# A change to a kernel

A Trainium2 kernel in raw Bass. Each change is traced through the code before it is run; then its result is given, and at the end why.

## The inputs

From the reference program:

~~~python
kernel_name = 'mk_cond_seq_d2_seqx_r2_dd6e07'
~~~

The reference program's inputs, by name, type and shape:

~~~text
x: float32 [8, 1024, 512]
cond_2048: float32 [8, 1024]
mask_BxS_ff1: float32 [8, 1024]
L0_cond_norm_w: float32 [512]
L0_cond_norm_b: float32 [512]
L0_cond_q_w: float32 [512, 512]
L0_cond_q_b: float32 [512]
L0_cond_k_w: float32 [512, 512]
L0_cond_k_b: float32 [512]
L0_cond_v_w: float32 [512, 512]
L0_cond_v_b: float32 [512]
L0_cond_emb_w: float32 [1024, 1024]
L0_cond_emb_b: float32 [1024]
L0_cond_sb_norm_w: float32 [512]
L0_cond_sb_norm_b: float32 [512]
L0_cond_out_w: float32 [512, 512]
L0_cond_out_b: float32 [512]
L1_cond_ln_g: float32 [512]
L1_cond_ln_b: float32 [512]
L1_cond_ada_w: float32 [1536, 1024]
L1_cond_ada_b: float32 [1536]
L1_cond_in_proj_w: float32 [2048, 512]
L1_cond_conv_w: float32 [1024, 4]
L1_cond_conv_b: float32 [1024]
L1_cond_x_proj_w: float32 [96, 1024]
L1_cond_dt_proj_w: float32 [1024, 64]
L1_cond_dt_proj_b: float32 [1024]
L1_cond_A_log: float32 [1024, 16]
L1_cond_D_param: float32 [1024]
L1_cond_out_proj_w: float32 [512, 1024]
~~~

## The kernel

This version passes the check below. Parts that the changes do not touch are left out, as marked.

~~~python
import numpy as np
from contextlib import ExitStack
import concourse.bass as bass
from concourse import mybir
from concourse.alu_op_type import AluOpType as ALU
F32 = mybir.dt.float32
F32R = mybir.dt.float32r
ACT = mybir.ActivationFunctionType
P = 128
B, T, D = 8, 1024, 512
H, HD = 16, 32
TE = 1024
DI, NS, DTR, DC = 1024, 16, 64, 4
XD = DTR + 2 * NS
NT = T // P
KD = D // P
KE = TE // P
ND = DI // P
HG = P // HD
G = D // P
TB = T // 512
DG = 2
DL = ND // DG
EPS = 1e-5
BIG = 1e6
TILES = HG * NT
HALF = NT // 2
SR = 4
M_LAG, T_LAG, A_LAG = 1, 3, 4
C_LAG = A_LAG + HALF - 1
Y_LAG = C_LAG + 1
PRO = 10
COLS = {}
# ... lines 34 to 38 left out
NPAR = _at
class Signal:
    def __init__(self, sem, per, first=0):
        self.sem, self.per, self.first = sem, per, first
    def reach(self, eng, b, n, alone=False):
        eng.wait_ge(self.sem, b * self.per + (n + self.first))
        if alone:
            eng.nop(nofuse=True)
def build(nc, x, condT, mask, params, q_w, k_w, v_w, v_b, emb_w, emb_b, out_w, out_b,
          adaT, ada_b, inT, xpT, dtT, D_row, opT, out):
    ctx = ExitStack()
    with ctx:
        def sb(name, shape):
            return ctx.enter_context(nc.sbuf_tensor(name, shape, F32))
        def sig(name, per, first=0):
            return Signal(ctx.enter_context(nc.semaphore(name)), per, first)
        b_rows = nc.dram_tensor("b_rows", (NS, T), F32).ap()
        gate_rows = nc.dram_tensor("gate_rows", (B, D), F32).ap()
        x1_keep = nc.dram_tensor("x1_keep", (P, NT * D), F32).ap()
        area_xT = sb("area_xT", [P, KD, T])
        area_w1 = sb("area_w1", [P, KD * T])
        area_w2 = sb("area_w2", [P, KD * T])
        area_u = sb("area_u", [P, ND * T])
        area_dt = sb("area_dt", [P, DL * T])
        area_h = sb("area_h", [P, 2 * DL * T])
        area_s = sb("area_s", [P, 4 * T])
        area_acc = sb("area_acc", [P, NT * DI])
        xdT = sb("xdT", [P, T])
        xT = area_xT
        X = area_u[:, 0:NT * D].rearrange("p (n d) -> p n d", n=NT)
        Y = area_u[:, NT * D:2 * NT * D].rearrange("p (n d) -> p n d", n=NT)
# ... lines 70 to 72 left out
        V = area_acc[:, 4 * T:5 * T].rearrange("p (m c) -> p m c", m=NT)
        mask_add = area_acc[:, 5 * T:6 * T]
        yT = area_acc[:, 6 * T:6 * T + 2 * P].rearrange("p (r c) -> p r c", r=2)
        q_stack = ctx.enter_context(nc.sbuf_tensor("q_stack", [P, 2, T], F32R))
        k_stack = ctx.enter_context(nc.sbuf_tensor("k_stack", [P, 2, T], F32R))
        PT = area_h[:, :].rearrange("p (r m c) -> p r m c", r=2, m=NT)
        S = area_s[:, 0:SR * T].rearrange("p (r t) -> p r t", r=SR)
# ... lines 80 to 84 left out
        wz = area_w1[:, :].rearrange("p (k c) -> p k c", k=KD)
        wp = area_w2[:, :].rearrange("p (k c) -> p k c", k=ND)
        U = area_u[:, :].rearrange("p (n t) -> p n t", n=ND)
        dT = area_dt[:, :].rearrange("p (n t) -> p n t", n=DL)
        hs = area_h[:, :].rearrange("p (r n t) -> p r n t", r=2, n=DL)
# ... lines 90 to 92 left out
        XW = T + 8
        xin = area_h[:, 0:2 * XW].rearrange("p (r t) -> p r t", r=2)
        cv = area_h[:, 2 * XW:2 * XW + 2 * T].rearrange("p (r t) -> p r t", r=2)
        dtmp = area_h[:, 0:DL * T].rearrange("p (r t) -> p r t", r=DL)
        wxp = area_h[:, 5 * T:5 * T + ND * XD].rearrange("p (k c) -> p k c", k=ND)
        D_bc = area_h[:, 6 * T:7 * T]
        sz = area_h[:, 0:2 * DI].rearrange("p (r d) -> p r d", r=2)
        ygT = area_h[:, 2 * DI:4 * DI].rearrange("p (r k c) -> p r k c", r=2, k=ND)
        res = area_h[:, 4 * DI:4 * DI + 2 * D].rearrange("p (r d) -> p r d", r=2)
        x1t = area_h[:, 4 * DI + 2 * D:4 * DI + 4 * D].rearrange("p (r d) -> p r d", r=2)
        par = sb("par", [P, NPAR])
        def col(name, i, n=1):
            at = COLS[name][0]
            return par[:, at + i:at + i + n]
        ident = sb("ident", [P, P])
        vb_bc = area_w2[:, 0:D]
        ob_bc = area_w2[:, D:2 * D]
        gate_bc = sb("gate_bc", [P, D])
        wdt = sb("wdt", [P, DI])
        C_nat = sb("C_nat", [P, NT, NS])
        negA = sb("negA", [P, ND * NS])
        gain0, shift0 = sb("gain0", [P, B * KD]), sb("shift0", [P, B * KD])
        gain1, shift1 = sb("gain1", [P, B * KD]), sb("shift1", [P, B * KD])
        stats = sb("stats", [P, NT, 6])
        mv = sb("mv", [P, NT, 2])
        rv = sb("rv", [P, NT])
        rstd = sb("rstd", [P, NT])
        nmr = sb("nmr", [P, NT])
        negmax = sb("negmax", [P, TILES])
        den = sb("den", [P, TILES])
        rden = sb("rden", [P, TILES])
        warm = sb("warm", [P, 1])
        emb_st = area_h[:, :].rearrange("p (k c) -> p k c", k=KE)
        ada_st = [area_acc[:, k * 3 * D:(k + 1) * 3 * D] if k < 5 else area_u[:, (k - 5) * 3 * D:(k - 4) * 3 * D]
                  for k in range(KE)]
        silu_c = area_dt[:, 0:KE * B].rearrange("p (k b) -> p k b", k=KE)
        condc = area_dt[:, KE * B:2 * KE * B].rearrange("p (k b) -> p k b", k=KE)
        erow = area_xT[0:B, :, :].rearrange("p k t -> p (k t)")[:, 0:5 * D]
        ebias = area_s[0:B, 0:5 * D]
# ... lines 132 to 134 left out
        ps = ctx.enter_context(nc.psum_tensor("ps", [P, 8, 512], F32))
        def banks(i, n=TB):
            return ps[:, i:i + n, :].rearrange("p a c -> p (a c)")
        s_par = sig("params_loaded", 0)
# ... lines 139 to 147 left out
        s_gate = sig("gate_stored", 0)
# ... lines 149 to 155 left out
        s_wz = sig("wz_loaded", 16)
        s_wp = sig("wp_loaded", 16)
        s_gbc = sig("gate_broadcast", 16)
        s_x1s = sig("x1_stored", 16)
        s_x1l = [sig(f"x1_tile_loaded{r}", 16 * NT // 2) for r in range(2)]
# ... lines 161 to 163 left out
        class Norm:
            def __init__(self, n):
                self.stats = sig(f"{n}_stats", NT)
                self.mv = sig(f"{n}_mean_var", NT)
                self.small = sig(f"{n}_small_steps", 3)
                self.rstd = sig(f"{n}_rstd", 1)
                self.xhat = sig(f"{n}_xhat", NT)
                self.tp = sig(f"{n}_transposed", 2 * KD)
                self.ready = sig(f"{n}_ready", 2 * KD)
# ... lines 173 to 208 left out
        s_dl = sig("dt_log", ND)
        s_dt = sig("dt_ready", ND)
        s_du = sig("dtu_ready", ND)
        UN = ND * NS
        s_dbu = sig("dbu_ready", UN, DL + 1)
        s_da = sig("da_ready", UN)
        s_h = sig("h_ready", UN, 2)
        s_ht = sig("h_transposed", DG * NS * NT, NT + 1)
        s_acc = sig("acc_added", DG * NS * NT, NT + 1)
        s_zp = sig("z_projected", NT, 1)
        s_sz = sig("silu_z_ready", NT)
        s_yg = sig("gated", NT, 1)
        s_ygt = sig("gated_transposed", NT)
        s_yge = sig("gatedT_ready", NT)
        s_o = sig("ssm_out_projected", NT, 1)
        s_og = sig("out_gated", NT, 1)
        s_oa = sig("out_ready", NT)
        block = ctx.enter_context(nc.Block())
        @block.sync
        def _(sp):
            for r in range(2):
                sp.sem_inc(s_out[r].sem, s_out[r].first)
                sp.sem_inc(s_stk[r].sem, s_stk[r].first)
            sp.dma_start(par[:, :], params).then_inc(s_par.sem, 16)
            sp.dma_start(condc, condT.rearrange("(k p) b -> p k b", p=P)).then_inc(s_par.sem, 16)
            sp.dma_start(ebias[:, 0:2 * D], emb_b.partition_broadcast(B)).then_inc(s_par.sem, 16)
            sp.dma_start(ebias[:, 2 * D:5 * D], ada_b.partition_broadcast(B)).then_inc(s_par.sem, 16)
            sp.dma_start(wdt[0:DTR, :], dtT).then_inc(s_par.sem, 16)
            for k in range(KE):
                sp.dma_start(emb_st[:, k, :], emb_w[k * P:(k + 1) * P, :]).then_inc(s_emb.sem, 16)
                sp.dma_start(ada_st[k], adaT[k * P:(k + 1) * P, :]).then_inc(s_emb.sem, 16)
            sp.wait_ge(s_erb.sem, 1)
            sp.dma_start(gate_rows, erow[:, 4 * D:5 * D]).then_inc(s_gate.sem, 16)
            sp.wait_ge(s_gate.sem, 16)
            sp.wait_ge(s_pro.sem, PRO)
            with sp.Fori(0, B) as b:
                s_o.reach(sp, b, 0, alone=True)
                with sp.Fori(0, G) as g:
                    s_qk.reach(sp, b, g * 2)
                    sp.dma_start(wq, q_w[:, bass.ds(g * P, P)].rearrange("(k p) c -> p k c", p=P)).then_inc(s_wqk.sem, 16)
                    sp.dma_start(wk, k_w[:, bass.ds(g * P, P)].rearrange("(k p) c -> p k c", p=P)).then_inc(s_wqk.sem, 16)
                    for j in range(HG):
                        s_sc.reach(sp, b, g * TILES + (j - 1) * NT)
# ... lines 252 to 260 left out
                s_vev.reach(sp, b, 2 * G)
                sp.dma_start(wx, inT[:, 0:DI].rearrange("(k p) c -> p k c", p=P)).then_inc(s_wx.sem, 16)
                s_av.reach(sp, b, G * HG * 2)
                sp.dma_start(wxp, xpT.rearrange("(k p) c -> p k c", p=P)).then_inc(s_xpd.sem, 16)
                sp.dma_start(D_bc, D_row.partition_broadcast(P)).then_inc(s_xpd.sem, 16)
                s_x1.reach(sp, b, NT)
                sp.dma_start(x1_keep, area_u[:, 0:NT * D]).then_inc(s_x1s.sem, 16)
                sp.dma_start(wz, inT[:, DI:2 * DI].rearrange("(k p) c -> p k c", p=P)).then_inc(s_wz.sem, 16)
                s_ip.reach(sp, b, ND)
                sp.dma_start(wp, opT.rearrange("(k p) c -> p k c", p=P)).then_inc(s_wp.sem, 16)
                s_xde.reach(sp, b, 1)
                sp.dma_start(b_rows, xdT[DTR:DTR + NS, :]).then_inc(s_bst.sem, 16)
                s_bst.reach(sp, b, 16, alone=True)
                for dg in range(DG):
                    with sp.Fori(0, NS // 2) as i:
                        for q in range(2):
                            s_dbu.reach(sp, b, i * (2 * DL) + DL * (dg * NS + q - 1))
                            sp.dma_start(bb[:, q, :], b_rows[bass.ds(i * 2 + q, 1), :].rearrange("a t -> (a t)")
                                         .partition_broadcast(P)).then_inc(s_bb[q].sem, 16)
                s_acc.reach(sp, b, DG * NS * NT)
                s_x1s.reach(sp, b, 16)
                for n in range(2):
                    sp.dma_start(x1t[:, n, :], x1_keep[:, n * D:(n + 1) * D]).then_inc(s_x1l[n].sem, 16)
                for n in range(NT):
                    s_oa.reach(sp, b, n + 1)
                    sp.dma_start(out[bass.ds(b, 1), n * P:(n + 1) * P, :].rearrange("a p d -> (a p) d"),
                                 res[:, n % 2, :]).then_inc(s_out[n % 2].sem, 16)
                    if n + 2 < NT:
                        sp.dma_start(x1t[:, n % 2, :], x1_keep[:, (n + 2) * D:(n + 3) * D]).then_inc(s_x1l[n % 2].sem, 16)
            for r in range(2):
                sp.wait_ge(s_out[r].sem, s_out[r].first + B * NT // 2 * 16)
        @block.gpsimd
        def _(pool):
            pool.sem_inc(s_dbu.sem, s_dbu.first)
            pool.memset(ident[:, :], 0.0).then_inc(s_ones.sem, 1)
            pool.wait_ge(s_ones.sem, 1)
            pool.memset(wdt[DTR:P, :], 0.0).then_inc(s_ones.sem, 1)
            pool.wait_ge(s_ones.sem, 2)
            pool.memset(xdT[XD:P, :], 0.0).then_inc(s_ones.sem, 1)
            pool.wait_ge(s_ones.sem, 3)
            pool.affine_select(out=ident[:, :], in_=ident[:, :], compare_op=ALU.not_equal, fill=1.0, base=0,
                               pattern=[[-1, P]], channel_multiplier=1).then_inc(s_ones.sem, 1)
            pool.wait_ge(s_pro.sem, PRO)
            pool.wait_ge(s_gate.sem, 16)
            with pool.Fori(0, B) as b:
                s_dbu.reach(pool, b, 0, alone=True)
                pool.dma_start(X, x[bass.ds(b, 1), :, :].rearrange("a (n p) d -> p (a n) d", p=P)).then_inc(s_x.sem, 16)
                s_yg.reach(pool, b, 0, alone=True)
                pool.dma_start(mask_add, mask[bass.ds(b, 1), :].rearrange("a t -> (a t)").partition_broadcast(P)
                             ).then_inc(s_mask.sem, 16)
                s_zp.reach(pool, b, 0, alone=True)
                pool.dma_start(wv, v_w.rearrange("(k p) c -> p k c", p=P)).then_inc(s_wvo.sem, 16)
                pool.dma_start(wo, out_w.rearrange("(k p) c -> p k c", p=P)).then_inc(s_wvo.sem, 16)
                s_o.reach(pool, b, 0, alone=True)
                pool.dma_start(vb_bc, v_b.partition_broadcast(P)).then_inc(s_wvo.sem, 16)
                pool.dma_start(ob_bc, out_b.partition_broadcast(P)).then_inc(s_wvo.sem, 16)
                s_og.reach(pool, b, 0, alone=True)
                pool.dma_start(gate_bc[:, :], gate_rows[bass.ds(b, 1), :].rearrange("a t -> (a t)").partition_broadcast(P)
                             ).then_inc(s_gbc.sem, 16)
                s_wvo.reach(pool, b, 64)
                for n in range(NT):
                    n0.xhat.reach(pool, b, NT)
                    pool.tensor_tensor(X[:, n, :], X[:, n, :], ob_bc[:, :], ALU.add).then_inc(s_xob.sem, 1)
                for dg in range(DG):
                    for dl in range(DL):
                        n = dg * DL + dl
                        s_dt.reach(pool, b, n + 1)
                        if n == 0:
                            s_ut.reach(pool, b, NT)
                        pool.tensor_tensor(U[:, n, :], U[:, n, :], dT[:, dl, :], ALU.mult).then_inc(s_du.sem, 1)
                    with pool.Fori(0, NS // 2) as i:
                        for q in range(2):
                            for dl in range(DL):
                                k = (dg * NS + q) * DL + dl
                                if q == 0:
                                    s_du.reach(pool, b, dg * DL + dl + 1)
                                if dl == 0:
                                    s_bb[q].reach(pool, b, i * 16 + 16 * (dg * NS // 2 + 1))
                                s_h.reach(pool, b, i * (2 * DL) + k - 1)
                                pool.tensor_tensor(dbu[:, dl % 2, :], U[:, dg * DL + dl, :], bb[:, q, :], ALU.mult
                                                   ).then_inc(s_dbu.sem, 1)
        @block.scalar
        def _(act):
            act.wait_ge(s_par.sem, 16 * 5)
            nc.scalar.activation(silu_c, condc, ACT.Silu).then_inc(s_silc.sem, 1)
            nc.scalar.activation(negA[:, :], col("alog", 0, ND * NS), ACT.Exp).then_inc(s_ea.sem, 1)
            def norm_act(N, b, gains, shifts, func):
                N.small.reach(act, b, 2)
                nc.scalar.activation(rstd[:, :], rv[:, :], ACT.Sqrt).then_inc(N.rstd.sem, 1)
                for hf in range(2):
                    for k in range(KD):
                        N.tp.reach(act, b, hf * KD + k + 1, alone=True)
                        nc.scalar.activation(xT[:, k, hf * 512:(hf + 1) * 512], ps[:, hf * KD + k, :], func,
                                             scale=gains(k), bias=shifts(k)).then_inc(N.ready.sem, 1)
            act.wait_ge(s_pro.sem, PRO)
            with act.Fori(0, B) as b:
                norm_act(n0, b, lambda k: col("nw", k), lambda k: col("nb", k), ACT.Identity)
                nc.scalar.activation(warm[:, :], negA[:, 0:1], ACT.Exp).then_inc(s_warm.sem, 1)
                with act.Fori(0, G) as g:
                    for i, (part, name) in enumerate(((q_part, "qb"), (k_part, "kb"))):
                        s_qk.reach(act, b, g * 2 + i + 1, alone=True)
                        if i == 0:
                            for r in range(2):
                                s_stk[r].reach(act, b, g * 256, alone=True)
                        nc.scalar.activation(part[0].bitcast(F32R), banks(2 * i), ACT.Identity,
                                             bias=par[:, bass.ds(g + COLS[name][0], 1)]).then_inc(s_hi.sem, 1)
                    for s in range(M_LAG, TILES + T_LAG):
                        t = s - M_LAG
# ... lines 369 to 373 left out
                        if t >= 0:
# ... lines 375 to 383 left out
                            nc.scalar.activation(PT[:, (t // HALF) % 2, HALF:NT, c * P:(c + 1) * P],
                                                 ps[:, 5, :].rearrange("p (m c) -> p m c", m=HALF),
                                                 ACT.Copy).then_inc(s_pa.sem, 1)
                norm_act(n1, b, lambda k: gain0[:, bass.ds(b * KD + k, 1)], lambda k: shift0[:, bass.ds(b * KD + k, 1)],
                         ACT.Silu)
# ... lines 389 to 391 left out
                for n in range(ND + 1):
                    if n < ND:
# ... lines 394 to 400 left out
                        nc.scalar.activation(cv[:, n % 2, :], banks(2 * (n % 4)), ACT.Identity,
                                             scale=col("cw", n * DC + DC - 1), bias=col("cb", n)).then_inc(s_c0.sem, 1)
                    m = n - 1
                    if m >= 0:
                        if m == 0:
                            s_x1s.reach(act, b, 16)
                        s_cv.reach(act, b, (DC - 1) * (m + 1))
                        nc.scalar.activation(U[:, m, :], cv[:, m % 2, :], ACT.Silu).then_inc(s_u.sem, 1)
                s_xd.reach(act, b, 1)
                nc.scalar.activation(xdT[0:XD, :], banks(0)[0:XD, :], ACT.Copy).then_inc(s_xde.sem, 1)
                for dg in range(DG):
                    for dl in range(DL):
                        s_dm.reach(act, b, dg * DL + dl + 1)
                        nc.scalar.activation(dtmp[:, dl, :], dtmp[:, dl, :], ACT.Exp).then_inc(s_de.sem, 1)
                    for dl in range(DL):
                        s_de.reach(act, b, dg * DL + dl + 1)
                        nc.scalar.activation(dtmp[:, dl, :], dtmp[:, dl, :], ACT.Ln, bias=1.0).then_inc(s_dl.sem, 1)
                    nc.scalar.activation(warm[:, :], negA[:, 0:1], ACT.Exp).then_inc(s_warm.sem, 1)
                    s_dt.reach(act, b, (dg + 1) * DL, alone=True)
                    with act.Fori(0, NS // 2) as i:
                        for q in range(2):
                            for dl in range(DL):
                                k = (dg * NS + q) * DL + dl
                                s_h.reach(act, b, i * (2 * DL) + k - 1, alone=True)
                                nc.scalar.activation(banks(2 * (dl % 2)), dT[:, dl, :], ACT.Exp,
                                                     scale=negA[:, bass.ds(i * 2 + ((dg * DL + dl) * NS + q), 1)]
                                                     ).then_inc(s_da.sem, 1)
                for s in range(NT + 1):
                    if s < NT:
                        s_zp.reach(act, b, s + 1)
                        if s >= 2:
                            s_yg.reach(act, b, s - 1)
                        elif s == 0:
                            s_acc.reach(act, b, DG * NS * NT)
                        nc.scalar.activation(sz[:, s % 2, :], banks(2 * (s % 2)), ACT.Silu).then_inc(s_sz.sem, 1)
                    t = s - 1
                    if t >= 0:
                        s_ygt.reach(act, b, t + 1)
                        if t >= 2:
                            s_o.reach(act, b, t - 1)
                        nc.scalar.activation(ygT[:, t % 2, :, :].rearrange("p k c -> p (k c)"), banks(4), ACT.Copy
                                             ).then_inc(s_yge.sem, 1)
        @block.vector
        def _(dve):
            v = nc.vector
            dve.sem_inc(s_h.sem, s_h.first)
            dve.sem_inc(s_acc.sem, s_acc.first)
            dve.sem_inc(s_yg.sem, s_yg.first)
            dve.sem_inc(s_og.sem, s_og.first)
            dve.wait_ge(s_er.sem, 1)
# ... lines 451 to 455 left out
            for scale_i, shift_i, w, bb_, gain, shift in ((0, 1, "sw", "sb", gain0, shift0), (3, 2, "lg", "lb", gain1, shift1)):
                def by_b(a):
                    return a[:, :].rearrange("p (b k) -> p k b", k=KD)
                def chan(name):
                    return col(name, 0, KD).unsqueeze(2).to_broadcast([P, KD, B])
                v.tensor_scalar_add(one_plus, ecol[:, scale_i], 1.0).then_inc(s_pro.sem, 1)
                dve.wait_ge(s_pro.sem, at + 1)
                v.tensor_tensor(by_b(gain), one_plus, chan(w), ALU.mult).then_inc(s_pro.sem, 1)
                v.tensor_tensor(prod, one_plus, chan(bb_), ALU.mult).then_inc(s_pro.sem, 1)
                dve.wait_ge(s_pro.sem, at + 3)
                v.tensor_tensor(by_b(shift), prod, ecol[:, shift_i], ALU.add).then_inc(s_pro.sem, 1)
                dve.wait_ge(s_pro.sem, at + 4)
                at += 4
            dve.wait_ge(s_ea.sem, 1)
            v.tensor_scalar_mul(negA[:, :], negA[:, :], -1.0).then_inc(s_pro.sem, 1)
            assert at + 1 == PRO
            dve.wait_ge(s_pro.sem, PRO)
            def norm_dve(N, b, src, arrived):
                for n in range(NT):
                    arrived(n)
# ... lines 476 to 484 left out
                v.scalar_tensor_tensor(out=nmr[:, :], in0=mv[:, :, 0], scalar=-1.0, in1=rstd[:, :],
                                       op0=ALU.mult, op1=ALU.mult).then_inc(N.small.sem, 1)
                N.small.reach(dve, b, 3)
                for n in range(NT):
                    v.tensor_scalar(xhat[:, n, :], src[:, n, :], rstd[:, n:n + 1], nmr[:, n:n + 1],
                                    ALU.mult, ALU.add).then_inc(N.xhat.sem, 1)
            with dve.Fori(0, B) as b:
                norm_dve(n0, b, X, lambda n: s_x.reach(dve, b, 16) if n == 0 else None)
                s_mask.reach(dve, b, 16)
                v.tensor_scalar(mask_add, mask_add, -1.0, BIG, ALU.add, ALU.mult).then_inc(s_madd.sem, 1)
                s_madd.reach(dve, b, 1)
                s_wvo.reach(dve, b, 64, alone=True)
                with dve.Fori(0, G) as g:
# ... lines 498 to 507 left out
                    v.tensor_tensor(V, V, par[:, bass.ds(b * NT + COLS["mask"][0], NT)].unsqueeze(2)
                                    .to_broadcast([P, NT, P]), ALU.mult).then_inc(s_vev.sem, 1)
                    for s in range(M_LAG, TILES + Y_LAG):
                        t = s - M_LAG
# ... lines 512 to 562 left out
                for n in range(ND):
                    s_c0.reach(dve, b, n + 1)
                    for i in range(DC - 1):
                        if i:
                            s_cv.reach(dve, b, (DC - 1) * n + i)
                        v.scalar_tensor_tensor(out=cv[:, n % 2, :], in0=xin[:, n % 2, i:i + T],
                                               scalar=col("cw", n * DC + i), in1=cv[:, n % 2, :],
                                               op0=ALU.mult, op1=ALU.add).then_inc(s_cv.sem, 1)
                s_ct.reach(dve, b, 1)
                v.tensor_copy(C_nat[:, :, :], banks(2).rearrange("p (n c) -> p n c", n=NT)[:, :, DTR + NS:XD]
                              ).then_inc(s_cn.sem, 1)
                s_xpd.reach(dve, b, 32)
                for n in range(NT):
                    s_ut.reach(dve, b, n + 1)
                    v.tensor_tensor(acc[:, n, :], banks(4 + 2 * (n % 2)), D_bc[:, :], ALU.mult).then_inc(s_ai.sem, 1)
                s_ai.reach(dve, b, NT)
                s_cn.reach(dve, b, 1)
                for dg in range(DG):
# ... lines 581 to 587 left out
                    for dl in range(DL):
                        n = dg * DL + dl
                        s_dl.reach(dve, b, n + 1)
                        v.scalar_tensor_tensor(out=dT[:, dl, :], in0=banks(2 * dl), scalar=col("dtb", n),
                                               in1=dtmp[:, dl, :], op0=ALU.add, op1=ALU.max).then_inc(s_dt.sem, 1)
                    s_dt.reach(dve, b, (dg + 1) * DL, alone=True)
                    def scan(r, q, dl):
                        k = (dg * NS + r) * DL + dl
                        s_da.reach(dve, b, k + 1)
                        s_dbu.reach(dve, b, k + 1)
                        if dl == 0:
                            s_ht.reach(dve, b, NT * (dg * NS + r - 1))
                        v.tensor_tensor_scan(out=hs[:, q, dl, :], data0=banks(2 * (dl % 2)), data1=dbu[:, dl % 2, :],
                                             initial=0.0, op0=ALU.mult, op1=ALU.add).then_inc(s_h.sem, 1)
                    def add(r, n):
                        k = (dg * NS + r) * NT + n
                        s_ht.reach(dve, b, k + 1)
                        s_acc.reach(dve, b, k + 1 - NT)
                        part = acc[:, n, dg * 512:(dg + 1) * 512]
                        c_col = C_nat[:, n, r:r + 1] if isinstance(r, int) else C_nat[:, n, bass.ds(r, 1)]
                        v.scalar_tensor_tensor(out=part, in0=ps[:, 4 + n % 4, :], scalar=c_col, in1=part,
                                               op0=ALU.mult, op1=ALU.add).then_inc(s_acc.sem, 1)
                    def scan_and_add(r, q):
                        for dl in range(DL):
                            scan(r, q, dl)
                            add(r - 1, 2 * dl)
                            add(r - 1, 2 * dl + 1)
# ... lines 615 to 624 left out
                for s in range(NT + 2):
                    if s < NT:
                        s_sz.reach(dve, b, s + 1)
                        v.tensor_tensor(acc[:, s, :], acc[:, s, :], sz[:, s % 2, :], ALU.mult).then_inc(s_yg.sem, 1)
                    t = s - 2
                    if t >= 0:
                        s_o.reach(dve, b, t + 1)
                        if t >= 2:
                            s_out[t % 2].reach(dve, b, 16 * (t // 2))
                        v.tensor_tensor(res[:, t % 2, :], ps[:, 6 + t % 2, :], gate_bc[:, :], ALU.mult
                                        ).then_inc(s_og.sem, 1)
                        s_og.reach(dve, b, t + 1)
                        s_x1l[t % 2].reach(dve, b, 16 * (t // 2 + 1))
                        v.tensor_tensor(res[:, t % 2, :], res[:, t % 2, :], x1t[:, t % 2, :], ALU.add
                                        ).then_inc(s_oa.sem, 1)
        @block.tensor
        def _(pe):
            pe.sem_inc(s_qk.sem, s_qk.first)
# ... lines 643 to 645 left out
            pe.sem_inc(s_o.sem, s_o.first)
            def mm(out, lhsT, rhs, k, last):
                return nc.tensor.matmul(out, lhsT, rhs, start=(k == 0), stop=(k == last))
            pe.wait_ge(s_silc.sem, 1)
# ... lines 650 to 660 left out
            last.then_inc(s_ec.sem, 1)
            def norm_pe(N, b):
                for hf in range(2):
                    N.xhat.reach(pe, b, (hf + 1) * HALF)
                    for k in range(KD):
                        for c in range(HALF):
                            last = nc.tensor.transpose(ps[:, hf * KD + k, c * P:(c + 1) * P],
                                                       xhat[:, hf * HALF + c, k * P:(k + 1) * P], ident[:, :])
                        last.then_inc(N.tp.sem, 1)
            with pe.Fori(0, B) as b:
# ... lines 671 to 759 left out
                for n in range(NT):
# ... lines 761 to 766 left out
                    if n == 1:
                        s_xde.reach(pe, b, 1)
                        for m in range(NT):
                            last = nc.tensor.transpose(ps[:, 2 + m // 4, (m % 4) * P:(m % 4 + 1) * P],
                                                       xdT[:, m * P:(m + 1) * P], ident[:, :])
                        last.then_inc(s_ct.sem, 1)
                s_cn.reach(pe, b, 1)
                s_ai.reach(pe, b, NT)
                for dg in range(DG):
                    if dg:
                        s_acc.reach(pe, b, dg * NS * NT)
                    for dl in range(DL):
                        n = dg * DL + dl
                        for th in range(TB):
                            last = mm(ps[:, 2 * dl + th, :], wdt[:, n * P:(n + 1) * P],
                                      xdT[:, th * 512:(th + 1) * 512], 0, 0)
                        last.then_inc(s_dp.sem, 1)
                    s_dt.reach(pe, b, (dg + 1) * DL, alone=True)
                    with pe.Fori(0, NS // 2) as i:
                        for q in range(2):
                            s_h.reach(pe, b, i * (2 * DL) + (dg * NS + q + 1) * DL)
                            for n in range(NT):
                                s_acc.reach(pe, b, i * (2 * NT) + (dg * NS + q) * NT + n - 3)
                                for dl in range(DL):
                                    last = nc.tensor.transpose(ps[:, 4 + n % 4, dl * P:(dl + 1) * P],
                                                               hs[:, q, dl, n * P:(n + 1) * P], ident[:, :])
                                last.then_inc(s_ht.sem, 1)
                s_acc.reach(pe, b, DG * NS * NT)
                s_wz.reach(pe, b, 16)
                for s in range(NT + 2):
                    if s < NT:
                        if s >= 2:
                            s_sz.reach(pe, b, s - 1)
                        for c in range(2):
                            for k in range(KD):
                                last = mm(ps[:, 2 * (s % 2) + c, :], xT[:, k, s * P:(s + 1) * P],
                                          wz[:, k, c * 512:(c + 1) * 512], k, KD - 1)
                        last.then_inc(s_zp.sem, 1)
                    t = s - 1
                    if 0 <= t < NT:
                        s_yg.reach(pe, b, t + 1)
                        if t >= 1:
                            s_yge.reach(pe, b, t)
                        for k in range(ND):
                            last = nc.tensor.transpose(ps[:, 4 + k // 4, (k % 4) * P:(k % 4 + 1) * P],
                                                       acc[:, t, k * P:(k + 1) * P], ident[:, :])
                        last.then_inc(s_ygt.sem, 1)
                    t = s - 2
                    if t >= 0:
                        s_yge.reach(pe, b, t + 1)
                        if t == 0:
                            s_wp.reach(pe, b, 16)
                        if t >= 2:
                            s_og.reach(pe, b, t - 1)
                        for k in range(ND):
                            last = mm(ps[:, 6 + t % 2, :], ygT[:, t % 2, k, :], wp[:, k, :], k, ND - 1)
                        last.then_inc(s_o.sem, 1)
    return nc
def kernel(**inputs):
    import concourse.bacc as bacc
    from concourse.bass_utils import run_bass_kernel_spmd
    def get(name):
        return np.asarray(inputs[name])
    def cols(a):
        return a.reshape(-1, P).T
    l0, l1 = "L0_cond_", "L1_cond_"
# ... lines 833 to 852 left out
    args = [nc.dram_tensor(name, a.shape, mybir.dt.from_np(a.dtype), kind="ExternalInput").ap()
            for name, a in arrays.items()]
    args.append(nc.dram_tensor("out", (B, T, D), F32, kind="ExternalOutput").ap())
# ... lines 856 to 859 left out
~~~

## The check

Each version is built for the chip and then run in the instruction-level simulator with its race detector on. The run must end, and the outputs must be finite and agree with the reference within bounds. A version can fail by a data race, a semaphore race, a deadlock, NaN or inf, wrong values, a read of memory that it has not written, or a refusal by the build. The simulator fills memory that was never written with NaN and refuses most reads of bytes that still belong to an earlier tile. The race detector takes semaphore waits and drains, with what follows from them, as order. Queue order serves between TensorE's matmuls and transposes, except in the row-tile case below; on another engine it does not order a compute instruction's write after an earlier compute instruction's read, whatever the distance. It also counts as data races, when nothing orders them, two engines on one PSUM bank and 32-partition quadrant, reads included; two matmuls from different row tiles of one tiling mode into one bank and quadrant; and two Pool instructions in which different Q7 cores both read or both write the same 16 partitions, the cores being counted from each operand's start partition. A wait on an engine's compute instruction covers its earlier compute instructions. Most reads of SBUF or PSUM bytes last written under another tensor's name are refused, padding included.

## Change 1, to the kernel above

~~~diff
--- before.py
+++ after.py
@@ -20,6 +20,7 @@
 G = D // P
 TB = T // 512
 DG = 2
+ZU = NT * 2
 DL = ND // DG
 EPS = 1e-5
 BIG = 1e6
@@ -55,6 +56,7 @@
         b_rows = nc.dram_tensor("b_rows", (NS, T), F32).ap()
         gate_rows = nc.dram_tensor("gate_rows", (B, D), F32).ap()
         x1_keep = nc.dram_tensor("x1_keep", (P, NT * D), F32).ap()
+        z_keep = nc.dram_tensor("z_keep", (P, NT * DI), F32).ap()
         area_xT = sb("area_xT", [P, KD, T])
         area_w1 = sb("area_w1", [P, KD * T])
         area_w2 = sb("area_w2", [P, KD * T])
@@ -100,6 +102,7 @@
         ygT = area_h[:, 2 * DI:4 * DI].rearrange("p (r k c) -> p r k c", r=2, k=ND)
         res = area_h[:, 4 * DI:4 * DI + 2 * D].rearrange("p (r d) -> p r d", r=2)
         x1t = area_h[:, 4 * DI + 2 * D:4 * DI + 4 * D].rearrange("p (r d) -> p r d", r=2)
+        gate_bc = area_h[:, 4 * DI + 4 * D:4 * DI + 5 * D]
         par = sb("par", [P, NPAR])
         def col(name, i, n=1):
             at = COLS[name][0]
@@ -107,7 +110,6 @@
         ident = sb("ident", [P, P])
         vb_bc = area_w2[:, 0:D]
         ob_bc = area_w2[:, D:2 * D]
-        gate_bc = sb("gate_bc", [P, D])
         wdt = sb("wdt", [P, DI])
         C_nat = sb("C_nat", [P, NT, NS])
         negA = sb("negA", [P, ND * NS])
@@ -122,6 +124,7 @@
         den = sb("den", [P, TILES])
         rden = sb("rden", [P, TILES])
         warm = sb("warm", [P, 1])
+        z_st = sb("z_st", [P, 512])
         emb_st = area_h[:, :].rearrange("p (k c) -> p k c", k=KE)
         ada_st = [area_acc[:, k * 3 * D:(k + 1) * 3 * D] if k < 5 else area_u[:, (k - 5) * 3 * D:(k - 4) * 3 * D]
                   for k in range(KE)]
@@ -215,7 +218,10 @@
         s_h = sig("h_ready", UN, 2)
         s_ht = sig("h_transposed", DG * NS * NT, NT + 1)
         s_acc = sig("acc_added", DG * NS * NT, NT + 1)
-        s_zp = sig("z_projected", NT, 1)
+        s_zp = sig("z_projected", ZU, 1)
+        s_zc = sig("z_copied", ZU)
+        s_zs = sig("z_stored", 16 * ZU, 1)
+        s_zl = [sig(f"z_tile_loaded{r}", 16 * NT // 2) for r in range(2)]
         s_sz = sig("silu_z_ready", NT)
         s_yg = sig("gated", NT, 1)
         s_ygt = sig("gated_transposed", NT)
@@ -229,6 +235,7 @@
             for r in range(2):
                 sp.sem_inc(s_out[r].sem, s_out[r].first)
                 sp.sem_inc(s_stk[r].sem, s_stk[r].first)
+            sp.sem_inc(s_zs.sem, s_zs.first)
             sp.dma_start(par[:, :], params).then_inc(s_par.sem, 16)
             sp.dma_start(condc, condT.rearrange("(k p) b -> p k b", p=P)).then_inc(s_par.sem, 16)
             sp.dma_start(ebias[:, 0:2 * D], emb_b.partition_broadcast(B)).then_inc(s_par.sem, 16)
@@ -279,14 +286,20 @@
                                          .partition_broadcast(P)).then_inc(s_bb[q].sem, 16)
                 s_acc.reach(sp, b, DG * NS * NT)
                 s_x1s.reach(sp, b, 16)
-                for n in range(2):
-                    sp.dma_start(x1t[:, n, :], x1_keep[:, n * D:(n + 1) * D]).then_inc(s_x1l[n].sem, 16)
+                s_zs.reach(sp, b, 16 * ZU)
+                def load_tile(n):
+                    sp.dma_start(sz[:, n % 2, :], z_keep[:, n * DI:(n + 1) * DI]).then_inc(s_zl[n % 2].sem, 16)
+                    sp.dma_start(x1t[:, n % 2, :], x1_keep[:, n * D:(n + 1) * D]).then_inc(s_x1l[n % 2].sem, 16)
+                load_tile(0)
+                load_tile(1)
+                sp.dma_start(gate_bc, gate_rows[bass.ds(b, 1), :].rearrange("a t -> (a t)").partition_broadcast(P)
+                             ).then_inc(s_gbc.sem, 16)
                 for n in range(NT):
                     s_oa.reach(sp, b, n + 1)
                     sp.dma_start(out[bass.ds(b, 1), n * P:(n + 1) * P, :].rearrange("a p d -> (a p) d"),
                                  res[:, n % 2, :]).then_inc(s_out[n % 2].sem, 16)
                     if n + 2 < NT:
-                        sp.dma_start(x1t[:, n % 2, :], x1_keep[:, (n + 2) * D:(n + 3) * D]).then_inc(s_x1l[n % 2].sem, 16)
+                        load_tile(n + 2)
             for r in range(2):
                 sp.wait_ge(s_out[r].sem, s_out[r].first + B * NT // 2 * 16)
         @block.gpsimd
@@ -301,7 +314,6 @@
             pool.affine_select(out=ident[:, :], in_=ident[:, :], compare_op=ALU.not_equal, fill=1.0, base=0,
                                pattern=[[-1, P]], channel_multiplier=1).then_inc(s_ones.sem, 1)
             pool.wait_ge(s_pro.sem, PRO)
-            pool.wait_ge(s_gate.sem, 16)
             with pool.Fori(0, B) as b:
                 s_dbu.reach(pool, b, 0, alone=True)
                 pool.dma_start(X, x[bass.ds(b, 1), :, :].rearrange("a (n p) d -> p (a n) d", p=P)).then_inc(s_x.sem, 16)
@@ -314,9 +326,6 @@
                 s_o.reach(pool, b, 0, alone=True)
                 pool.dma_start(vb_bc, v_b.partition_broadcast(P)).then_inc(s_wvo.sem, 16)
                 pool.dma_start(ob_bc, out_b.partition_broadcast(P)).then_inc(s_wvo.sem, 16)
-                s_og.reach(pool, b, 0, alone=True)
-                pool.dma_start(gate_bc[:, :], gate_rows[bass.ds(b, 1), :].rearrange("a t -> (a t)").partition_broadcast(P)
-                             ).then_inc(s_gbc.sem, 16)
                 s_wvo.reach(pool, b, 64)
                 for n in range(NT):
                     n0.xhat.reach(pool, b, NT)
@@ -417,28 +426,40 @@
                         nc.scalar.activation(dtmp[:, dl, :], dtmp[:, dl, :], ACT.Ln, bias=1.0).then_inc(s_dl.sem, 1)
                     nc.scalar.activation(warm[:, :], negA[:, 0:1], ACT.Exp).then_inc(s_warm.sem, 1)
                     s_dt.reach(act, b, (dg + 1) * DL, alone=True)
-                    with act.Fori(0, NS // 2) as i:
-                        for q in range(2):
-                            for dl in range(DL):
-                                k = (dg * NS + q) * DL + dl
-                                s_h.reach(act, b, i * (2 * DL) + k - 1, alone=True)
-                                nc.scalar.activation(banks(2 * (dl % 2)), dT[:, dl, :], ACT.Exp,
-                                                     scale=negA[:, bass.ds(i * 2 + ((dg * DL + dl) * NS + q), 1)]
-                                                     ).then_inc(s_da.sem, 1)
+                    def decay(r, z_unit):
+                        for dl in range(DL):
+                            k = (dg * NS + r) * DL + dl
+                            s_h.reach(act, b, k - 1, alone=True)
+                            a_col = r + (dg * DL + dl) * NS
+                            a_col = negA[:, a_col:a_col + 1] if isinstance(r, int) else negA[:, bass.ds(a_col, 1)]
+                            nc.scalar.activation(banks(2 * (dl % 2)), dT[:, dl, :], ACT.Exp, scale=a_col
+                                                 ).then_inc(s_da.sem, 1)
+                            if dl == 1 and z_unit is not None:
+                                keep_z(z_unit)
+                    def keep_z(u):
+                        k = u + dg * NS // 2
+                        s_zp.reach(act, b, k + 1, alone=True)
+                        s_zs.reach(act, b, k * 16, alone=True)
+                        nc.scalar.activation(z_st[:, :], ps[:, 7, :], ACT.Copy).then_inc(s_zc.sem, 1)
+                        s_zc.reach(act, b, k + 1, alone=True)
+                        cols = slice(k * 512, (k + 1) * 512) if isinstance(k, int) else bass.ds(k * 512, 512)
+                        act.dma_start(z_keep[:, cols], z_st[:, :]).then_inc(s_zs.sem, 16)
+                    decay(0, None)
+                    decay(1, None)
+                    with act.Fori(0, NS // 2 - 1) as i:
+                        decay(i * 2 + 2, None)
+                        decay(i * 2 + 3, i)
+                    keep_z(NS // 2 - 1)
                 for s in range(NT + 1):
                     if s < NT:
-                        s_zp.reach(act, b, s + 1)
-                        if s >= 2:
-                            s_yg.reach(act, b, s - 1)
-                        elif s == 0:
-                            s_acc.reach(act, b, DG * NS * NT)
-                        nc.scalar.activation(sz[:, s % 2, :], banks(2 * (s % 2)), ACT.Silu).then_inc(s_sz.sem, 1)
+                        s_zl[s % 2].reach(act, b, 16 * (s // 2 + 1))
+                        nc.scalar.activation(sz[:, s % 2, :], sz[:, s % 2, :], ACT.Silu).then_inc(s_sz.sem, 1)
                     t = s - 1
                     if t >= 0:
                         s_ygt.reach(act, b, t + 1)
                         if t >= 2:
                             s_o.reach(act, b, t - 1)
-                        nc.scalar.activation(ygT[:, t % 2, :, :].rearrange("p k c -> p (k c)"), banks(4), ACT.Copy
+                        nc.scalar.activation(ygT[:, t % 2, :, :].rearrange("p k c -> p (k c)"), banks(2 * (t % 2)), ACT.Copy
                                              ).then_inc(s_yge.sem, 1)
         @block.vector
         def _(dve):
@@ -605,7 +626,7 @@
                         s_acc.reach(dve, b, k + 1 - NT)
                         part = acc[:, n, dg * 512:(dg + 1) * 512]
                         c_col = C_nat[:, n, r:r + 1] if isinstance(r, int) else C_nat[:, n, bass.ds(r, 1)]
-                        v.scalar_tensor_tensor(out=part, in0=ps[:, 4 + n % 4, :], scalar=c_col, in1=part,
+                        v.scalar_tensor_tensor(out=part, in0=ps[:, 4 + n % 3, :], scalar=c_col, in1=part,
                                                op0=ALU.mult, op1=ALU.add).then_inc(s_acc.sem, 1)
                     def scan_and_add(r, q):
                         for dl in range(DL):
@@ -631,7 +652,7 @@
                         s_o.reach(dve, b, t + 1)
                         if t >= 2:
                             s_out[t % 2].reach(dve, b, 16 * (t // 2))
-                        v.tensor_tensor(res[:, t % 2, :], ps[:, 6 + t % 2, :], gate_bc[:, :], ALU.mult
+                        v.tensor_tensor(res[:, t % 2, :], ps[:, 6 + t % 2, :], gate_bc, ALU.mult
                                         ).then_inc(s_og.sem, 1)
                         s_og.reach(dve, b, t + 1)
                         s_x1l[t % 2].reach(dve, b, 16 * (t // 2 + 1))
@@ -775,43 +796,46 @@
                 for dg in range(DG):
                     if dg:
                         s_acc.reach(pe, b, dg * NS * NT)
+                        s_zc.reach(pe, b, dg * NS // 2)
                     for dl in range(DL):
                         n = dg * DL + dl
                         for th in range(TB):
                             last = mm(ps[:, 2 * dl + th, :], wdt[:, n * P:(n + 1) * P],
                                       xdT[:, th * 512:(th + 1) * 512], 0, 0)
                         last.then_inc(s_dp.sem, 1)
-                    s_dt.reach(pe, b, (dg + 1) * DL, alone=True)
-                    with pe.Fori(0, NS // 2) as i:
-                        for q in range(2):
-                            s_h.reach(pe, b, i * (2 * DL) + (dg * NS + q + 1) * DL)
-                            for n in range(NT):
-                                s_acc.reach(pe, b, i * (2 * NT) + (dg * NS + q) * NT + n - 3)
-                                for dl in range(DL):
-                                    last = nc.tensor.transpose(ps[:, 4 + n % 4, dl * P:(dl + 1) * P],
-                                                               hs[:, q, dl, n * P:(n + 1) * P], ident[:, :])
-                                last.then_inc(s_ht.sem, 1)
+                    s_dt.reach(pe, b, (dg + 1) * DL)
+                    if dg == 0:
+                        s_wz.reach(pe, b, 16)
+                    for r in range(dg * NS, (dg + 1) * NS):
+                        s_h.reach(pe, b, (r + 1) * DL)
+                        for n in range(NT):
+                            s_acc.reach(pe, b, r * NT + n - (2 if n >= 3 else (1, 1, 4)[n]))
+                            for dl in range(DL):
+                                last = nc.tensor.transpose(ps[:, 4 + n % 3, dl * P:(dl + 1) * P],
+                                                           hs[:, r % 2, dl, n * P:(n + 1) * P], ident[:, :])
+                            last.then_inc(s_ht.sem, 1)
+                            if n in ((3, 5), (1, 3))[r % 2]:
+                                k = 2 * (r % 2) + (n >= (5, 3)[r % 2])
+                                u = r // 2
+                                if k == 0 and u:
+                                    s_zc.reach(pe, b, u)
+                                last = mm(ps[:, 7, :], xT[:, k, (u // 2) * P:(u // 2 + 1) * P],
+                                          wz[:, k, (u % 2) * 512:(u % 2 + 1) * 512], k, KD - 1)
+                                if k == KD - 1:
+                                    last.then_inc(s_zp.sem, 1)
                 s_acc.reach(pe, b, DG * NS * NT)
-                s_wz.reach(pe, b, 16)
-                for s in range(NT + 2):
-                    if s < NT:
-                        if s >= 2:
-                            s_sz.reach(pe, b, s - 1)
-                        for c in range(2):
-                            for k in range(KD):
-                                last = mm(ps[:, 2 * (s % 2) + c, :], xT[:, k, s * P:(s + 1) * P],
-                                          wz[:, k, c * 512:(c + 1) * 512], k, KD - 1)
-                        last.then_inc(s_zp.sem, 1)
-                    t = s - 1
-                    if 0 <= t < NT:
+                s_zc.reach(pe, b, ZU)
+                for s in range(NT + 1):
+                    t = s
+                    if t < NT:
                         s_yg.reach(pe, b, t + 1)
-                        if t >= 1:
-                            s_yge.reach(pe, b, t)
+                        if t >= 2:
+                            s_yge.reach(pe, b, t - 1)
                         for k in range(ND):
-                            last = nc.tensor.transpose(ps[:, 4 + k // 4, (k % 4) * P:(k % 4 + 1) * P],
+                            last = nc.tensor.transpose(ps[:, 2 * (t % 2) + k // 4, (k % 4) * P:(k % 4 + 1) * P],
                                                        acc[:, t, k * P:(k + 1) * P], ident[:, :])
                         last.then_inc(s_ygt.sem, 1)
-                    t = s - 2
+                    t = s - 1
                     if t >= 0:
                         s_yge.reach(pe, b, t + 1)
                         if t == 0:
~~~

### Trace

**Step 1. The hunks, in order.**
- Constants: `ZU = NT * 2` = 16.
- DRAM: new `z_keep` (128, 8192).
- SBUF: `gate_bc` moves to `area_h` 6144..6656 and its own tensor goes. New `z_st` [128, 512].
- Signals: `s_zp` has per 16, first 1. New `s_zc` (per 16), `s_zs` (per 256, first 1), and `s_zl[0..1]` (per 64).
- SP: an initial `sem_inc` of `s_zs`; a `s_zs` wait; `load_tile` fills `sz[:, n % 2]` and `x1t[:, n % 2]`; the gate broadcast.
- Pool: loses the `s_gate` wait, the `s_og` wait and the gate load.
- ACT: `decay` and `keep_z` (bank 7 to `z_st` to `z_keep`). The tail Silu works in place on `sz`, and ygT is copied from banks 0-1 or 2-3.
- DVE: `add` reads bank `4 + n % 3`, and the gate operand's spelling changes.
- PE: transposes rotate over banks 4, 5, 6; z matmuls go into bank 7 among them; the tail has only transposes and output matmuls.

**Step 2. Space and legality.** `gate_bc` and `z_st` are both 2048 bytes per partition, so the SBUF total is unchanged. `area_h` holds 8192 floats: res ends at 5120, x1t at 6144, gate at 6656. ACT reads PSUM and writes fp32 SBUF, which is allowed, and DMA touches only SBUF and DRAM.

**Step 3. Does the three-bank rotation cover reuse?** PE waits for `r * NT + n - (2 if n >= 3 else (1, 1, 4)[n])`.
- n=0, bank 4: last user is n=6 of r-1, needing 8r-1 adds. The wait is 8r-1.
- n=1, bank 5: last user is n=7, needing 8r. The wait is 8r.
- n=2, bank 6: last user is n=5, needing 8r-2. The wait is 8r-2.
- n=3, bank 4: last user is n=0 of this r, needing 8r+1. The wait is 8r+1. At n=7 it is 8r+5, after add n=4.

All the counts match.

**Step 4. The z matmuls.** On even r, k=0 comes at n=3 and k=1 at n=5; on odd r, k=2 at n=1 and k=3 at n=3. Unit u=r//2 runs 0..15, and the last matmul increments `s_zp`. Only k=0 has `start`. The transposes between them use other banks, so the accumulation in bank 7 keeps its written bits; the Trainium skill's PSUM page puts the clearing at one bank and its quadrants. `s_zc.reach(pe, b, u)` holds unit u until the copy of unit u-1. Before the dt projection of dg=1, which uses banks 0..7, `s_zc.reach(pe, b, dg * NS // 2)` asks for 8 copies.

**Step 5. Can `keep_z` stall the scan?** For i=0, `keep_z(0)` follows decay(3, dl=1) and needs `s_zp` count 1, which comes at r=1, n=3. That PE point needs 8 scans and 9 adds, and add(1, 0) follows scan(2, 0). None of these needs a decay beyond r=2. In turn PE at r=2, n=3 waits for `s_zc` 1. ACT reaches that copy after decay k=13, which needs 12 scans, all of r=0..2. Those are also what PE at r=2 already waited for. For i=6, decay(15) precedes `keep_z(6)`; unit 7 is copied after the loop from a projection made at r=15, n=3. No cycle lies here.

**Step 6. `z_st` and `z_keep`.** Each copy waits for `s_zs` at k*16 plus first, so the previous store has finished reading `z_st`. The store is issued after `s_zc` reaches k+1. One store is in flight at a time, so counts do not mix. SP waits for `s_zs` at 256 before reading `z_keep`. No fault shows.

**Step 7. Overwrites in `area_h` and acc.** SP waits for all 256 adds, hence all transposes of hs, before loading `sz`. The gate load comes after the same wait. The DVE line that waits on `s_gbc` is in a part left out, so its position cannot be stated. Pool's `mask_add` load goes over acc tile 5 once `s_yg` is full. Gate 7 depends on `s_zl[1]` at 64, which is tile 7, loaded after `s_oa` 6, and that follows output matmul 5 and hence PE transpose 5. That chain would order the overwrite, and it also shows that z loads now depend on finished outputs.

**Step 8. Tail, first trips at b=0.** SP issues `load_tile(0)` and `load_tile(1)`, then the gate, then in the n loop:
`s_oa.reach(sp, b, n + 1)`, the store, and `if n + 2 < NT: load_tile(n + 2)`.
So tile 2 is loaded only after `s_oa` reaches 1.

ACT: `s_zl[s % 2].reach(act, b, 16 * (s // 2 + 1))`.
- s=0: `s_zl[0]` ≥ 16, met by tile 0. `s_sz` becomes 1.
- s=1: `s_zl[1]` ≥ 16, met by tile 1. `s_sz` becomes 2; then ygT 0 is copied.
- s=2: `s_zl[0]` ≥ 32, which needs tile 2.

DVE keeps its order. Inside `for s in range(NT + 2)`:
- s=0: `s_sz` ≥ 1, gate tile 0, `s_yg` count 1.
- s=1: `s_sz` ≥ 2, gate tile 1, `s_yg` count 2.
- s=2: first `s_sz.reach(dve, b, s + 1)`, that is `s_sz` ≥ 3. Only after it and the gating comes t=0, with `s_o`, `s_og` and the `s_oa` increment.

Question: can `s_oa` reach 1 before `s_sz` reaches 3? The only `s_oa` increment printed follows the s=2 `s_sz` wait on the same in-order queue.

**Step 9. Closing the loop of waits.** DVE at s=2 waits for Silu 2. ACT's Silu 2 waits for `s_zl[0]` = 32. SP's tile-2 load stands behind `s_oa` ≥ 1. `s_oa` is incremented by DVE at t=0, behind its own wait. The cycle is DVE to ACT to SP to DVE.

Before the change, Silu 2 depended on the PE projection and `s_yg` 1 only, so the loads of x1t two tiles ahead could follow `s_oa`. Now `sz` travels with them. Only two `sz` loads precede the first `s_oa` wait, while DVE wants three Silus before its first output.

**Step 10. PE in the tail.** PE runs transposes 0 and 1, and output matmul 0 after `s_yge` 1. At s=2 it waits for `s_yg` ≥ 3. It has raised `s_o` for t=0, but DVE is blocked before looking at it. PE cannot break the cycle. Banks 0..3 are free after the full `s_acc` wait, and reuse at t=2 waits for `s_yge` 1, so no earlier PSUM conflict appears.

**Step 11. Weighing.** The scan part, the bank rotation and the z store are ordered. The cycle in steps 8 and 9 is met in the first trip of the batch loop on every schedule and depends on no unseen value. The forecast is a hang in the tail at b=0, with DVE on `s_sz`, ACT on `s_zl[0]` and SP on `s_oa`.

Verdict before the run: it deadlocks (chance of passing: 3 in 100).

### Result

The version failed with a data race.

~~~text
RaceCondition: Single-core race (core 0)
WRITE(area_xT) without proper synchronization with prior op READ(area_xT) that updates gate_stored to 16, but this WRITE only waited on gate_stored >= 0. The prior op is SDMA packets on HWDGE queue of SP (qSPDynamicHW) engines 0,1,2,3,4,5,6,7 (#21 on engine 0).
Prior Instruction I-79 :  SP DMACopy wait:S[cond_rows_ready]>=1 out=[dt.float32@gate_rows_set:[[512, 8], [1, 512]]] in=[dt.float32@area_xT_set+2048:[[4096, 8], [1, 512]]] queue=qSPDynamicHW mode=Copy oob_is_err=True cce_op=AluOpType.bypass single_packet=False ant_dge_precooked=True  update:S[gate_stored]+=16
Current Instruction I-649 : ACT Activation out=[dt.float32@area_xT_set+2048:[[4096, 128], [1, 512]]] in=[dt.float32@ps_set+1024:[[4096, 128], [1, 512]], dt.float32@par_set+6:[[272, 128], [1, 1]], dt.float32@par_set+2:[[272, 128], [1, 1]], 0] func=ActivationFunctionType.Identity  update:S[norm0_ready]++1
~~~

## Trying a fix

I-79 is SP's `gate_rows` store. It reads erow columns 2048..2560, which are `xT` k=2 on partitions 0..7, and raises `gate_stored` to 16. I-649 is ACT's first-batch `norm_act` write there, behind waits reaching only `gate_stored` >= 0. Change 1 dropped Pool's `s_gate` wait together with the gate load. That wait also ordered Pool's X load, then DVE's norm, PE's transposes and ACT's write. SP's own wait is not on this chain. Restoring Pool's line supplies the order once, outside the batch loop. The race stopped the run before the tail, where steps 8 and 9 still hold: tile 2 of `sz` waits for `s_oa` 1 behind `s_sz` 3. That z load needs only `s_yg` n+1, so it must precede the `s_oa` wait.

~~~diff
--- before.py
+++ after.py
@@ -296,9 +296,12 @@
                              ).then_inc(s_gbc.sem, 16)
                 for n in range(NT):
+                    if n + 2 < NT:
+                        s_yg.reach(sp, b, n + 1)
+                        sp.dma_start(sz[:, n % 2, :], z_keep[:, (n + 2) * DI:(n + 3) * DI]).then_inc(s_zl[n % 2].sem, 16)
                     s_oa.reach(sp, b, n + 1)
                     sp.dma_start(out[bass.ds(b, 1), n * P:(n + 1) * P, :].rearrange("a p d -> (a p) d"),
                                  res[:, n % 2, :]).then_inc(s_out[n % 2].sem, 16)
                     if n + 2 < NT:
-                        load_tile(n + 2)
+                        sp.dma_start(x1t[:, n % 2, :], x1_keep[:, (n + 2) * D:(n + 3) * D]).then_inc(s_x1l[n % 2].sem, 16)
             for r in range(2):
                 sp.wait_ge(s_out[r].sem, s_out[r].first + B * NT // 2 * 16)
@@ -315,4 +318,5 @@
                                pattern=[[-1, P]], channel_multiplier=1).then_inc(s_ones.sem, 1)
             pool.wait_ge(s_pro.sem, PRO)
+            pool.wait_ge(s_gate.sem, 16)
             with pool.Fori(0, B) as b:
                 s_dbu.reach(pool, b, 0, alone=True)
~~~

The X load again follows the gate store. `s_yg` n+1 covers Silu n and the gate's read of `sz`, so its slot is free; Silu 2 then needs only gate 0, and z tile 3 needs `s_oa` 1, which DVE raises before `s_sz` 4. Each `s_zl` still counts four loads. Gate 7 stays behind ACT's `s_ygt` 6, so `mask_add` remains ordered. The unseen `s_gbc` wait is the main risk, since its load now comes late. Chance of passing: 82 in 100.

The patched version passed the check.

The run confirms that both edits together pass; neither was tested alone, and the patched version was not run on a chip. The restored Pool wait cures the race, and the split load removes the printed cycle. What is given up is an overlap: Pool's first load into `X`, which does not touch `erow`, again waits for the gate store. A wait on ACT before its batch loop would be a narrower place for the printed pair.

## Why change 1 failed

The rule that decides the race is the check's: a write by an engine needs an order made by semaphore waits or drains, with what follows from them, after an earlier DMA's read of the same bytes. Before the change Pool's wait began that order for `erow`.

The rule for the second fault, in the tail, is that an in-order queue reaches no increment that stands behind a wait not yet met.

On a chip the first pair is unordered too. The Trainium skill's overview says that engines synchronise only through semaphores, so a late store could put normalised activations into `gate_rows`. How often that would happen is not run.

The trace in hindsight. Step 1 noted that Pool "loses the `s_gate` wait", but no later step asked what that wait protected. The deleted wait looked like part of the gate load's move, while it also guarded the source `erow`, which lies inside `area_xT`.

Step 11 forecast the tail hang, met in the first trip of the batch loop "on every schedule", as the outcome. The race is between the prologue and the first normalisation, before any tail wait. Step 5 also says that `decay(15)` precedes `keep_z(6)`. In the code `keep_z(6)` stands inside `decay(15)`, after its activation for `dl == 1` and before the last two; no cycle follows from this.

The cycle of steps 8 and 9 holds on the printed code. It was never seen in a run, since the race stopped the failing version and the patched version no longer has the cycle.

To carry over. When a change deletes a wait, for instance because a load moves to another queue, list every buffer that the awaited work read or wrote, aliases included. Then find the order that remains to each later writer, and to each later reader of what that work wrote. Do this for prologue waits before ranking a fault found later in the program as the first.
